# A change to a kernel

A Trainium2 kernel in raw Bass. Each change is traced through the code before it is run; then its result is given, and at the end why.

## The inputs

From the reference program:

~~~python
kernel_name = 'mk_gnn_resnorm_d2_gnn_r8_1fa59f'
~~~

The reference program's inputs, by name, type and shape:

~~~text
x: float32 [6250, 128]
src: int32 [100000]
dst: int32 [100000]
edge_attr_128: float32 [100000, 128]
edge_weight: float32 [100000]
L0_gnn_W1: float32 [128, 128]
L0_gnn_b1: float32 [128]
L0_gnn_W2: float32 [128, 128]
L0_gnn_b2: float32 [128]
L1_gnn_fc_w: float32 [128, 128]
L1_gnn_fc_r_w: float32 [128, 128]
L1_gnn_attn_w: float32 [1, 384]
L1_gnn_loop_w: float32 [128, 128]
~~~

## The kernel

This version passes the check below. Parts that the changes do not touch are left out, as marked.

~~~python
import concourse.bass as bass
from concourse import mybir
from contextlib import ExitStack
FP32 = mybir.dt.float32
BF16 = mybir.dt.bfloat16
I32 = mybir.dt.int32
ALU = mybir.AluOpType
ACT = mybir.ActivationFunctionType
AX = mybir.AxisListType
N, E, D = 6250, 100000, 128
P = 128
W = 128
GT = 8
GE = GT * P
G = -(-E // GE)
T = G * GT
EB = -(-T // P)
TP = EB * P
HG = G // 2
UG = 14
IT = G // UG
RG = 7
RTN = G // RG
RT = RG * GT
BACK = (0, 1, 2, 0, 1, 2, 3)
NBACK = max(BACK) + 1
RHS = (0, 1, 2, 3, 4) * 2 + (0, 1, 2, 3)
NRH = max(RHS) + 1
RS = RG + NBACK + NRH - 2
CREDIT = 16
NB = -(-N // P)
NC = 7
NCH = NB // NC
NLAST = N - (NB - 1) * P
NA = NB * P + W
FT = E // P
REST = FT - (EB - 1) * P
FR = E - FT * P
LP, LW = 125, 800
FAR = float(1 << 20)
BIG = 1.0e30
EPS = 1.0e-5
SLOPE = 0.01
assert G * GE == T * P and IT * UG == G and 2 * RG == UG and HG == RG * IT and TP - T >= RT and NCH * NC == NB and LP * LW == E
def build(nc, x, src, dst, edge_attr, edge_weight, W1, b1, W2, b2, fc_w, fc_r_w, attn_w, loop_w, out):
    ctx = ExitStack()
    with ctx:
        def sb(name, shape, dt=FP32):
            return ctx.enter_context(nc.sbuf_tensor(name, shape, dt))
        def sem(name):
            return ctx.enter_context(nc.semaphore(name))
        def scratch(name, shape, dt=FP32):
            return nc.dram_tensor(name, shape, dt).ap()
        parked_d = scratch("parked_d", (HG, P, GT * D))
        h1_d = scratch("h1_d", (NB * P, D))
        x2_d = scratch("x2_d", (NB * P, D))
# ... lines 57 to 72 left out
        acc = sb("acc", [P, 2, NA])
        rows = acc[:, 1, 0:NB * D].rearrange("p (b d) -> p b d", d=D)
# ... lines 75 to 87 left out
        prod = acc[:, 1, 5500:5500 + GT * NB].rearrange("p (t a) -> p t a", a=NB)
# ... lines 89 to 101 left out
        base_row = sb("base_row", [1, EB * 16], I32)
        stage = sb("stage", [P, 2, RT], I32)
        ring = sb("ring", [P, RS, GT, D])
        S = sb("S", [P, 2, GT, W])
        SH = S[:, :, :, :].bitcast(BF16)
        ewS = sb("ewS", [P, 2, GT, 3], BF16)
        xsb = sb("xsb", [P, NB, D])
        x2T = sb("x2T", [P, NA])
        deg3 = x2T[0:3, :]
        dinv = sb("dinv", [P, NB])
# ... lines 112 to 120 left out
        w1 = sb("w1", [P, D])
        w2 = sb("w2", [P, D])
        aw3 = sb("aw3", [3, D])
        awT = sb("awT", [P, 3])
        fcwT = sb("fcwT", [P, D])
        fcrwT = sb("fcrwT", [P, D])
        wz = sb("wz", [P, D])
        v01 = sb("v01", [P, 2])
        v2B = sb("v2B", [P, D])
        b1B = sb("b1B", [P, D])
        b2B = sb("b2B", [P, D])
        bst = sb("bst", [P, NC, 6])
        mv = sb("mv", [P, NC, 2])
        sd = sb("sd", [P, NC])
        rs = sb("rs", [P, NC])
        epsc = sb("epsc", [P, 1])
        selC = ewC
        ends = 6 * LW
# ... lines 139 to 141 left out
        ps = [ctx.enter_context(nc.psum_tensor(f"ps{k}", [P, 512], FP32)) for k in range(8)]
        sems = {}
        def s(name):
            if name not in sems:
                sems[name] = sem(name)
            return sems[name]
# ... lines 148 to 156 left out
        def summed_by(p, n):
            return CREDIT + p * G + n
        def group(p, it, j):
            if p == 1:
                return it * UG + j, j % RG
            pair, fresh = divmod(j, 2)
            return it * RG + (pair + HG * fresh), pair if fresh else RG + BACK[pair % RG]
        def last_use(seq, j):
            return next(d for d in range(1, len(seq) + 1) if seq[(j - d) % len(seq)] == seq[j])
        def ecols(q, n=GT):
            return bass.ds(q * GT, n)
        def erows(ap, first, n):
            return ap[first * P:(first + n) * P].rearrange("(t p) -> t p", p=P)
        @block.sync
        def _(sp):
# ... lines 172 to 197 left out
            sp.dma_start(baseB[:, :], basef_d.rearrange("(a g) -> a g", a=1).broadcast_to([P, EB * 16])
                         ).then_inc(s("base_loaded"), 16)
            sp.dma_start(base_row[:, :], basei_d.rearrange("(a g) -> a g", a=1)).then_inc(s("base_loaded"), 16)
            sp.wait_ge(s("lo_made"), 1)
            sp.dma_start(lo_d.rearrange("(b t p) -> t b p", t=P, p=P), loH[:, :, :]).then_inc(s("lo_stored"), 16)
            sp.wait_ge(s("rank_rows"), 2)
            sp.dma_start(rank_d.rearrange("(b t p) -> t b p", t=P, p=P), loH[:, :, :]).then_inc(s("lo_stored"), 16)
            def store_chunks(table, made, stored, rows=rows):
                with sp.Fori(0, NCH) as c:
                    sp.wait_ge(made, c + 1)
                    sp.dma_start(table[bass.ds(c * NC * P, NC * P), :].rearrange("(b p) d -> p b d", p=P),
                                 rows[:, bass.ds(c * NC, NC), :]).then_inc(stored, 16)
            def park(r):
                with sp.Fori(0, RG) as t:
                    for j in range(RG):
                        sp.wait_ge(gathered[j], t * (16 * GT) + 16 * GT * (2 * r * RTN + 1))
                        sp.dma_start(parked_d[bass.ds(t * RG + j, 1), :, :].rearrange("a p n -> (a p) n"),
                                     ring[:, j, :, :]).then_inc(parked[j], 16)
                for j in range(RG):
                    sp.wait_ge(parked[j], 16 * RG * (r + 1))
            def reload(p, t, j):
                sp.wait_ge(s("summed"), t * UG + (summed_by(p, 1) + 2 * (j - last_use(BACK, j))))
                sp.dma_start(ring[:, RG + BACK[j], :, :], parked_d[bass.ds(t * RG + j, 1), :, :].rearrange("a p n -> (a p) n")
                             ).then_inc(reloaded[j], 16)
# ... lines 222 to 225 left out
            def rh_rows(q, n=GT):
                return edge_attr[bass.ds(q * GE, n * P), :].rearrange("(t p) d -> p t d", p=P)
            def load_last_rh(tile, loaded, tails):
                sp.dma_start(tile[0:FR, FT - (G - 1) * GT, :], edge_attr[FT * P:E, :]).then_inc(s("tail_loaded"), 16)
                sp.wait_ge(s("tail_loaded"), 16 * tails)
                sp.dma_start(tile[:, 0:FT - (G - 1) * GT, :], rh_rows(G - 1, FT - (G - 1) * GT)).then_inc(loaded, 16)
            store_chunks(h1_d, s("h1_made"), s("h1_stored"))
            for j in range(2):
                sp.wait_ge(lo_loaded[j], 16 * (G // 2 + 1))
            for j in range(2):
# ... lines 236 to 241 left out
            sp.dma_start(rh[:, 0], rh_rows(G - 2)).then_inc(rh_loaded[0], 16)
            sp.wait_ge(s("rh_dotted"), G - 2)
            load_last_rh(rh[:, 1], rh_loaded[1], 1)
            store_chunks(x2_d, s("x2_made"), s("x2_stored"), xsb)
            park(1)
            sp.wait_ge(s("selected"), 2 * G + 1)
            for j in range(2):
                sp.wait_ge(lo_loaded[j], 16 * (G + 2))
                sp.wait_ge(rank_loaded[j], 16 * (G // 2 + 1))
            def load_pair(t, j, last=False):
                reload(2, t, j)
                for h in range(2):
                    n = 2 * j + h
                    q, _ = group(2, t, n)
                    sp.wait_ge(s("summed"), t * UG + (summed_by(2, 1) + n - last_use(RHS, n)))
                    if last and h:
                        load_last_rh(rhv[RHS[n]], rh2_loaded[n], 2)
                    else:
                        sp.dma_start(rhv[RHS[n]], rh_rows(q)).then_inc(rh2_loaded[n], 16)
# ... lines 261 to 275 left out
        def _(pool):
            nc.gpsimd.memset(srcR[:, EB - 1, :], 0).then_inc(s("pads_set"), 1)
            nc.gpsimd.memset(dstR[:, EB - 1, :], int(FAR)).then_inc(s("pads_set"), 1)
            nc.gpsimd.memset(ewR[:, EB - 1, :], 0.0).then_inc(s("pads_set"), 1)
            nc.gpsimd.memset(xsb[:, NB - 1, :], 0.0).then_inc(s("pads_set"), 1)
            nc.gpsimd.memset(dprevL[:, 0:LW], -1).then_inc(s("pads_set"), 1)
            nc.gpsimd.memset(dnextL[:, 0:LW], -1).then_inc(s("pads_set"), 1)
            nc.gpsimd.iota(iota_i[:, :], [[1, P]], base=0, channel_multiplier=0).then_inc(s("iota_made"), 1)
            nc.gpsimd.iota(pidx_i[:, :], [[1, 1]], base=0, channel_multiplier=1).then_inc(s("iota_made"), 1)
            nc.gpsimd.memset(acc[:, 0, NB * P:NA], 0.0).then_inc(s("tails_set"), 1)
            nc.gpsimd.memset(x2T[:, :], 0.0).then_inc(s("tails_set"), 1)
            nc.gpsimd.memset(ones_h[:, :], 1.0).then_inc(s("tails_set"), 1)
            nc.gpsimd.memset(ones3[:, :], 1.0).then_inc(s("tails_set"), 1)
            nc.gpsimd.memset(epsc[:, :], EPS).then_inc(s("tails_set"), 1)
            def turn(p, table, t, half, free):
                first = p == 0 and isinstance(t, int)
                pool.wait_ge(s("staged"), t + (p * RTN + 1))
                for j in range(RG):
                    free(j)
                    pool.sem_inc(s("pool_passed"))
                    for k in range(GT):
                        c = j * GT + k
                        pool.indirect_dma_start(
                            ring[:, j, k, :], None, table[:, :],
                            bass.IndirectOffsetOnAxis(ap=stage[:, half, c:c + 1], axis=0)).then_inc(gathered[j], 16)
                    if j == RG // 2:
                        for m in range(RG):
                            if not (isinstance(t, int) and t + p == 0):
                                pool.wait_ge(gathered[m], t * (16 * GT) + 16 * GT * p * RTN)
                        pool.sem_inc(s("pool_passed"))
                        nc.gpsimd.tensor_copy(stage[:, 1 - half, :], srcC[:, bass.ds(t * RT + RT, RT)]).then_inc(s("staged"), 1)
            def parked_pass(p, table):
                r = p // 2
                turn(p, table, 0, 0, lambda j: None)
                with pool.Fori(0, RG // 2) as i:
                    for h in range(2):
                        turn(p, table, i * 2 + (1 + h), 1 - h, lambda j: pool.wait_ge(parked[j], i * 32 + 16 * (r * RG + 1 + h)))
                turn(p, table, RG, 1, lambda j: pool.wait_ge(parked[j], 16 * RG * (r + 1)))
                with pool.Fori(0, RG // 2) as i:
                    for h in range(2):
                        turn(p, table, i * 2 + (RG + 1 + h), h,
                             lambda j: pool.wait_ge(s("summed"), i * (2 * UG) + (summed_by(p, 2 * j + 2) + h * UG)))
            pool.wait_ge(s("src_cols"), 1)
            nc.gpsimd.tensor_copy(stage[:, 0, :], srcC[:, 0:RT]).then_inc(s("staged"), 1)
            parked_pass(0, x)
            pool.wait_ge(s("h1_stored"), 16 * NCH)
            with pool.Fori(0, RTN // 2) as i:
                for h in range(2):
                    turn(1, h1_d, i * 2 + h, h, lambda j: pool.wait_ge(s("summed"), i * UG + (summed_by(1, j + 1) + (h - 1) * RG)))
            nc.gpsimd.memset(s1P, 0.0).then_inc(s("s1_cleared"), 1)
            pool.wait_ge(s("x2_stored"), 16 * NCH)
            parked_pass(2, x2_d)
        @block.tensor
        def _(pe):
            nbatch = 0
            pe.wait_ge(s("ident_made"), 1)
            def rows_to_cols(tile, ready, count):
                nonlocal nbatch
                pe.wait_ge(ready, count)
                for h in range(2):
                    if nbatch >= 2:
# ... lines 337 to 402 left out
            def sum_pass(p):
                with pe.Fori(0, IT) as it:
                    for j in range(UG):
                        _, slot = group(p, 0, j)
                        if p == 1:
                            pe.wait_ge(gathered[slot], it * (2 * 16 * GT) + 16 * GT * (RTN + 1 + j // RG))
                        elif j % 2:
                            pe.wait_ge(gathered[slot], it * (16 * GT) + 16 * GT * (p * RTN + RG + 1))
                        else:
                            pe.wait_ge(reloaded[j // 2], it * 16 + 16 * (p // 2 * IT + 1))
                        pe.wait_ge(s("S_built"), it * UG + (p * (G + 1) + j + 1))
                        for k in range(GT):
                            last = nc.tensor.matmul(ps[2 + j % 2][:, 0:W], ring[:, slot, k, :], S[:, j % 2, k, :],
                                                    start=(k == 0), stop=(k == GT - 1))
                        if p == 2:
                            pe.wait_ge(rh2_loaded[j], it * 16 + 16)
                            for k in range(GT):
                                last = nc.tensor.matmul(ps[2 + j % 2][:, W:2 * W], rhv[RHS[j]][:, k, :], S[:, j % 2, k, :],
                                                        start=(k == 0), stop=(k == GT - 1))
                        last.then_inc(s("summed"), 1)
            sum_pass(0)
            def layer(weight, ready, count, made, evac, turned, psA, rows=rows):
                pe.wait_ge(ready, count)
                for c in range(NCH):
                    for b in range(NC):
                        pe.wait_ge(psA[0], c * NC + (b + 1))
                        nc.tensor.matmul(ps[4 + b % 4][:, 0:D], acc[:, 0, (c * NC + b) * P:(c * NC + b + 1) * P], weight[:, :],
                                         start=True, stop=True).then_inc(psA[1], 1)
                    pe.wait_ge(made, c + 1)
                    for b in range(NC):
                        if b % 4 == 0:
                            pe.wait_ge(evac, c * 2 + (b // 4 + 1))
                        last = nc.tensor.transpose(ps[b // 4][:, (b % 4) * P:(b % 4 + 1) * P],
                                                   rows[:, c * NC + b, :], ident[:, :])
                        if b in (3, NC - 1):
                            last.then_inc(turned, 1)
            layer(w1, s("acc_added"), G + 1, s("h1_made"), s("h1_evac"), s("h1_turned"), (s("l1_free"), s("l1_prod")))
            sum_pass(1)
            layer(w2, s("acc_added"), 2 * G + 2, s("x2_made"), s("x2_evac"), s("x2_turned"), (s("l2_free"), s("l2_prod")), xsb)
            pe.wait_ge(s("x2_evac"), 2 * NCH + 2)
            for b in range(NB):
                last = nc.tensor.matmul(ps[6][:, 2 * b:2 * b + 2], x2T[:, b * P:(b + 1) * P], v01[:, :], start=True, stop=True)
# ... lines 445 to 464 left out
            for n in range(4):
                pe.wait_ge(s("ends_made"), n + 1)
                nc.tensor.transpose(ps[6][0:1, 0:LP], lend[0:LP, 0:1], ident[0:LP, 0:LP])
                nc.tensor.transpose(ps[6][0:1, P:P + LP], lend[0:LP, 1:2], ident[0:LP, 0:LP]).then_inc(s("ends_turned"), 1)
                pe.wait_ge(s("carry_made"), n + 1)
                off = 2 if n % 2 else 0
                nc.tensor.transpose(ps[7][0:LP, 0:1], lcar[0:1, off:off + LP], ident[0:1, 0:1]).then_inc(s("carry_turned"), 1)
            pe.wait_ge(s("alpha_loaded"), 16 * (EB + 1))
            for h in range(2):
                n = min(4, EB - 4 * h)
                for b in range(n):
                    last = nc.tensor.transpose(ps[h][:, b * P:(b + 1) * P], rowF[:, 0, 4 * h + b, :], ident[:, :])
                last.then_inc(s("alpha_turned"), 1)
            sum_pass(2)
            pe.wait_ge(s("acc_added"), 3 * G + 3)
            for c in range(NCH):
                for b in range(NC):
                    pe.wait_ge(s("fin_free"), c * NC + (b + 1))
                    blk = slice((c * NC + b) * P, (c * NC + b + 1) * P)
                    nc.tensor.matmul(ps[4 + b % 4][:, 0:D], acc[:, 0, blk], fcwT[:, :], start=True, stop=False)
                    nc.tensor.matmul(ps[4 + b % 4][:, 0:D], acc[:, 1, blk], fcrwT[:, :], start=False, stop=False)
                    nc.tensor.matmul(ps[4 + b % 4][:, 0:D], x2T[:, blk], wz[:, :], start=False, stop=True
                                     ).then_inc(s("fin_prod"), 1)
        @block.scalar
        def _(act):
            act.wait_ge(s("deg_clamped"), 1)
            nc.scalar.activation(dtmp[:, 0, :], dtmp[:, 0, :], ACT.Sqrt).then_inc(s("deg_root"), 1)
            def evacuate(turned, count, evac, dest, col0, ready=None):
                with act.Fori(0, NCH) as c:
                    for h in range(2):
                        n = 4 if h == 0 else NC - 4
                        act.wait_ge(turned, c * 2 + (h + 1 + count))
                        act.sem_inc(s("act_passed"))
                        nc.scalar.copy(dest[:, bass.ds(c * (NC * P) + h * 4 * P, n * P)], ps[h][:, 0:n * P]
                                       ).then_inc(evac, 1)
            evacuate(s("x1_turned"), 0, s("x1_evac"), acc[:, 0, :], 0)
            def load_lo(r):
                def one(q, j):
                    for dram, tile, loaded in ((lo_d, loB, lo_loaded[j]), (rank_d, rankB, rank_loaded[j]))[:1 + r]:
                        act.dma_start(tile[:, j, :], dram[bass.ds(q * GE, GE)].rearrange("(a n) -> a n", a=1)
                                      .broadcast_to([P, GE])).then_inc(loaded, 16)
                for j in range(2):
                    one(j, j)
                with act.Fori(1, G // 2 + 1) as i:
                    for j in range(2):
                        act.wait_ge(s("onehot_built"), i * 2 + (j - 1 + r * (G + 1)))
                        one(i * 2 + j, j)
            act.wait_ge(s("lo_stored"), 32)
            load_lo(0)
            evacuate(s("h1_turned"), 0, s("h1_evac"), acc[:, 0, :], 0)
            with act.Fori(0, NCH) as c:
                for b in range(NC):
                    act.wait_ge(s("l2_free"), c * NC + (b + 4))
                    nc.scalar.activation(u[:, b, :], u[:, b, :], ACT.Sigmoid).then_inc(s("l2_sigm"), 1)
                act.wait_ge(s("l2_stats"), c + 1)
                nc.scalar.activation(sd[:, :], mv[:, :, 1], ACT.Sqrt, bias=epsc[:, 0:1]).then_inc(s("l2_root"), 1)
                for h in range(2):
                    n = 4 if h == 0 else NC - 4
                    act.wait_ge(s("x2_turned"), c * 2 + (h + 1))
                    act.sem_inc(s("act_passed"))
                    nc.scalar.copy(x2T[:, bass.ds(c * (NC * P) + h * 4 * P, n * P)], ps[h][:, 0:n * P]
                                   ).then_inc(s("x2_evac"), 1)
            act.wait_ge(s("s1_rows"), 1)
            act.dma_start(s1_d[:, :].rearrange("k (a p) -> a k p", p=P), s1rows[:, :, :]).then_inc(s("s1_stored"), 16)
            act.wait_ge(s("s1_stored"), 16)
# ... lines 530 to 543 left out
            act.dma_start(rowF[0:REST, 0, EB - 1, :], erows(al_d, (EB - 1) * P, REST)).then_inc(s("alpha_loaded"), 16)
            act.dma_start(rowF[REST:REST + 1, 0, EB - 1, 0:FR], al_d[FT * P:E].rearrange("(a n) -> a n", a=1)
                         ).then_inc(s("alpha_loaded"), 16)
            with act.Fori(0, NCH) as c:
                act.wait_ge(s("fin_stats"), c + 1)
                nc.scalar.activation(sd[:, :], mv[:, :, 1], ACT.Sqrt, bias=epsc[:, 0:1]).then_inc(s("fin_root"), 1)
        @block.vector
        def _(dve):
            v = nc.vector
            steps = [0]
            def link(ins):
                steps[0] += 1
                ins.then_inc(s("dve_step"), 1)
                dve.wait_ge(s("dve_step"), steps[0])
            dve.wait_ge(s("iota_made"), 2)
# ... lines 559 to 567 left out
            def cols_from(dest):
                for h in range(2):
                    n = min(4, EB - 4 * h) * P
                    ncol[0] += 1
                    dve.wait_ge(s("cols_ready"), ncol[0])
                    last = v.tensor_copy(dest[:, 4 * P * h:4 * P * h + n], ps[(ncol[0] - 1) % 2][:, 0:n])
                    last.then_inc(s("cols_copied"), 1)
# ... lines 575 to 626 left out
            dve.wait_ge(s("tails_set"), 5)
            def deg_onehot(q, slot):
                v.tensor_copy(ewS[:, slot, :, :], ewP[:, ecols(q), :])
                for k in range(GT):
                    last = v.tensor_scalar(SH[:, slot, k, 0:W], iota_h[:, :], rankC[:, bass.ds(q * GT + k, 1)], None, ALU.is_equal)
                last.then_inc(s("deg_onehot"), 1)
            deg_onehot(0, 0)
            dve.sem_inc(s("deg_state"), 1)
            with dve.Fori(0, G // 2) as i:
                for j in range(2):
                    deg_onehot(i * 2 + (j + 1), (j + 1) % 2)
                    b = dve.value_load(base_row[0:1, bass.ds(i * 2 + j, 1)], min_val=0, max_val=N - 1)
                    win = deg3[:, bass.ds(b, W)]
                    dve.wait_ge(s("deg_state"), i * 2 + (j + 1))
                    dve.wait_ge(s("deg_summed"), i * 2 + (j + 1))
                    ins = v.tensor_tensor(win, ps[5 + j][0:3, 0:W], win, ALU.add)
                    ins.then_inc(s("deg_state"), 1)
            dve.wait_ge(s("deg_cols"), 1)
            link(v.tensor_scalar(dinv[:, :], ps[7][:, 0:NB], 1.0, None, ALU.add))
            v.tensor_scalar(dtmp[:, 0, :], dinv[:, :], 1e-30, None, ALU.max).then_inc(s("deg_clamped"), 1)
            link(v.tensor_scalar(dtmp[:, 1, :], dinv[:, :], 0.0, None, ALU.is_gt))
            dve.wait_ge(s("deg_root"), 1)
# ... lines 649 to 657 left out
            def split3(parts, full, tmp):
                link(v.tensor_copy(parts[:, 0, :], full))
                link(v.tensor_tensor(tmp, full, parts[:, 0, :], ALU.subtract))
                link(v.tensor_copy(parts[:, 1, :], tmp))
                link(v.tensor_tensor(tmp, tmp, parts[:, 1, :], ALU.subtract))
                v.tensor_copy(parts[:, 2, :], tmp).then_inc(s("tables_split"), 1)
            def onehots(r, q, i, j):
                dve.wait_ge(lo_loaded[j], i * 16 + 16 * (r * (G // 2 + 1) + 1))
                last = v.tensor_scalar(ohL[:, j, :], loB[:, j, :], pidx[:, 0:1], None, ALU.is_equal)
                if r:
                    dve.wait_ge(rank_loaded[j], i * 16 + 16)
                    last = v.tensor_scalar(ohR[:, j, :], rankB[:, j, :], pidx[:, 0:1], None, ALU.is_equal)
                last.then_inc(s("onehot_built"), 1)
            def lookups(r, dest):
                onehots(r, 0, 0, 0)
                with dve.Fori(0, G // 2) as i:
                    for j in range(2):
# ... lines 675 to 684 left out
                        last.then_inc(s("selected"), 1)
            dve.wait_ge(s("x1_evac"), 2 * NCH + 2)
            split3(tab, dinv[:, :], dtmp[:, 1, :])
            dve.sem_inc(s("selected"), 1)
# ... lines 689 to 691 left out
            def build_S(q, slot, wcols):
                for k in range(GT):
                    col = bass.ds(q * GT + k, 1)
                    last = v.tensor_scalar(S[:, slot, k, :], iota[:, :], rankC[:, col], wcols[:, col], ALU.is_equal, ALU.mult)
                last.then_inc(s("S_built"), 1)
            def edge_pass(p, wcols, extra=None):
                naccs = 2 if p == 2 else 1
                build_S(0, 0, wcols)
                with dve.Fori(0, IT) as it:
                    for j in range(UG):
                        q, _ = group(p, it, j)
                        build_S(group(p, it, j + 1)[0], (j + 1) % 2, wcols)
                        if extra:
                            extra(q, it, j)
                        b = dve.value_load(base_row[0:1, bass.ds(q, 1)], min_val=0, max_val=N - 1)
                        win = acc[:, 0:naccs, bass.ds(b, W)]
                        dve.wait_ge(s("acc_added"), it * UG + (p * (G + 1) + j + 1))
                        dve.wait_ge(s("summed"), it * UG + summed_by(p, j + 1))
                        v.tensor_tensor(win, ps[2 + j % 2][:, 0:naccs * W].rearrange("p (a w) -> p a w", a=naccs), win, ALU.add
                                        ).then_inc(s("acc_added"), 1)
            dve.sem_inc(s("acc_added"), 1)
            edge_pass(0, t2C)
            dve.wait_ge(s("acc_added"), G + 1)
            dve.sem_inc(s("l1_free"), 3)
            dve.sem_inc(s("h1_evac"), 2)
            with dve.Fori(0, NCH) as c:
                for b in range(NC):
                    col = bass.ds(c * NC + b, 1)
                    dve.wait_ge(s("l1_prod"), c * NC + (b + 1))
                    v.scalar_tensor_tensor(u[:, b, :], ps[4 + b % 4][:, 0:D], dinv[:, col], b1B[:, :], ALU.mult, ALU.add
                                           ).then_inc(s("l1_free"), 1)
                for b in range(NC):
                    dve.wait_ge(s("l1_free"), c * NC + (b + 4))
                    last = v.tensor_scalar(rows[:, c * NC + b, :], u[:, b, :], 0.0, dinv[:, bass.ds(c * NC + b, 1)], ALU.max, ALU.mult)
                last.then_inc(s("h1_made"), 1)
            def dots(q, it, j):
                dve.wait_ge(rh_loaded[j % 2], it * (16 * UG // 2) + (16 * (j // 2 + 1)))
                dve.sem_inc(s("dve_passed"))
                for k in range(GT):
                    last = v.scalar_tensor_tensor(rh[:, j % 2, k, :], rh[:, j % 2, k, :], 1.0, v2B[:, :], ALU.mult, ALU.mult,
                                                  accum_out=t2C[:, bass.ds(q * GT + k, 1)])
                last.then_inc(s("rh_dotted"), 1)
            dve.wait_ge(s("h1_evac"), 2 * NCH + 2)
            dve.sem_inc(s("acc_added"), 1)
            edge_pass(1, ewC, dots)
            dve.wait_ge(s("acc_added"), 2 * G + 2)
            dve.sem_inc(s("l2_free"), 3)
            dve.sem_inc(s("x2_evac"), 2)
            dve.wait_ge(s("h1_stored"), 16 * NCH)
            with dve.Fori(0, NCH) as c:
                for b in range(NC):
                    col = bass.ds(c * NC + b, 1)
                    dve.wait_ge(s("l2_prod"), c * NC + (b + 1))
                    v.scalar_tensor_tensor(u[:, b, :], ps[4 + b % 4][:, 0:D], dinv[:, col], b2B[:, :], ALU.mult, ALU.add
                                           ).then_inc(s("l2_free"), 1)
                for b in range(NC):
                    dve.wait_ge(s("l2_sigm"), c * NC + (b + 1))
                    v.tensor_tensor(u[:, b, :], u[:, b, :], xsb[:, c * NC + b, :], ALU.add).then_inc(s("l2_res"), 1)
                for b in range(NC):
                    dve.wait_ge(s("l2_res"), c * NC + (b + 1))
                    v.bn_stats(bst[:, b, :], u[:, b, :]).then_inc(s("l2_bn"), 1)
                dve.wait_ge(s("l2_bn"), c * NC + NC)
                dve.sem_inc(s("dve_passed"))
                for b in range(NC):
                    last = v.bn_aggr(mv[:, b, :], bst[:, b, :])
                last.then_inc(s("l2_stats"), 1)
                dve.wait_ge(s("l2_root"), c + 1)
                v.reciprocal(rs[:, :], sd[:, :]).then_inc(s("l2_rs"), 1)
                dve.wait_ge(s("l2_rs"), c + 1)
                for b in range(NC):
                    last = v.tensor_scalar(xsb[:, c * NC + b, :], u[:, b, :], mv[:, b, 0:1], rs[:, b:b + 1], ALU.subtract, ALU.mult)
                last.then_inc(s("x2_made"), 1)
            dve.wait_ge(s("scores"), 1)
            score = ps[6][:, 0:2 * NB].rearrange("p (b k) -> p b k", k=2)
# ... lines 766 to 806 left out
            run_scan(tL, mL, penN[:, :], ALU.add, ALU.max, -BIG, True)
            v.tensor_tensor(eL, eL, tL, ALU.subtract).then_inc(s("e_shifted"), 1)
            dve.wait_ge(s("e_exp"), 1)
            run_scan(mL, eL, sameL[:, :], ALU.mult, ALU.add, 0.0, False)
            run_scan(tL, mL, penN[:, :], ALU.add, ALU.max, -BIG, True)
            link(v.reciprocal(tL, tL))
            link(v.memset(rowF[:, 0, EB - 1, :], 0.0))
            v.tensor_tensor(mL, eL, tL, ALU.mult).then_inc(s("alpha_made"), 1)
            for h in range(2):
                n = min(4, EB - 4 * h) * P
                dve.wait_ge(s("alpha_turned"), h + 1)
                link(v.tensor_copy(eC[:, 4 * P * h:4 * P * h + n], ps[h][:, 0:n]))
            v.memset(acc[:, :, :], 0.0).then_inc(s("acc_added"), 1)
            edge_pass(2, eC)
            dve.wait_ge(s("acc_added"), 3 * G + 3)
            dve.sem_inc(s("fin_free"), 3)
            dve.sem_inc(s("out_made"), 1)
            with dve.Fori(0, NCH) as c:
                dve.wait_ge(s("out_made"), c + 1)
                for b in range(NC):
                    dve.wait_ge(s("fin_prod"), c * NC + (b + 1))
                    v.scalar_tensor_tensor(u[:, b, :], ps[4 + b % 4][:, 0:D], 0.0, xsb[:, c * NC + b, :], ALU.max, ALU.add
                                           ).then_inc(s("fin_free"), 1)
                for b in range(NC):
                    dve.wait_ge(s("fin_free"), c * NC + (b + 4))
                    v.bn_stats(bst[:, b, :], u[:, b, :]).then_inc(s("fin_bn"), 1)
                dve.wait_ge(s("fin_bn"), c * NC + NC)
                dve.sem_inc(s("dve_passed"))
                for b in range(NC):
                    last = v.bn_aggr(mv[:, b, :], bst[:, b, :])
                last.then_inc(s("fin_stats"), 1)
                dve.wait_ge(s("fin_root"), c + 1)
                v.reciprocal(rs[:, :], sd[:, :]).then_inc(s("fin_rs"), 1)
                dve.wait_ge(s("fin_rs"), c + 1)
                for b in range(NC):
                    last = v.tensor_scalar(xsb[:, c * NC + b, :], u[:, b, :], mv[:, b, 0:1], rs[:, b:b + 1], ALU.subtract, ALU.mult)
                last.then_inc(s("out_made"), 1)
_INS = ['x', 'src', 'dst', 'edge_attr_128', 'edge_weight', 'L0_gnn_W1', 'L0_gnn_b1', 'L0_gnn_W2', 'L0_gnn_b2', 'L1_gnn_fc_w', 'L1_gnn_fc_r_w', 'L1_gnn_attn_w', 'L1_gnn_loop_w']
_OUTS = [((6250, 128), 'float32')]
def kernel(**inputs):
    import numpy as _np
    import concourse.bacc as _bacc
    from concourse import mybir as _mybir
    from concourse.bass_utils import run_bass_kernel_spmd as _run
    nc = _bacc.Bacc("TRN2", target_bir_lowering=False, num_devices=1)
    arrays, args = {}, []
    for name in _INS:
        a = _np.ascontiguousarray(inputs[name])
        arrays[f"in_{name}_dram"] = a
        args.append(nc.dram_tensor(f"in_{name}_dram", a.shape, _mybir.dt.from_np(a.dtype), kind="ExternalInput").ap())
    for i, (shape, dtype) in enumerate(_OUTS):
        dt = _mybir.dt.from_np(_np.dtype(dtype))
        args.append(nc.dram_tensor(f"out_{i}_dram", shape, dt, kind="ExternalOutput").ap())
    build(nc, *args)
    r = _run(nc, [arrays], core_ids=[0])
    got = tuple(r.results[0][f"out_{i}_dram"] for i in range(len(_OUTS)))
    return got[0]
~~~

## The check

Each version is built for the chip and then run in the instruction-level simulator with its race detector on. The run must end, and the outputs must be finite and agree with the reference within bounds. A version can fail by a data race, a semaphore race, a deadlock, NaN or inf, wrong values, a read of memory that it has not written, or a refusal by the build. The simulator fills memory that was never written with NaN and refuses most reads of bytes that still belong to an earlier tile.

## Change 1, to the kernel above

~~~diff
--- before.py
+++ after.py
@@ -7,6 +7,7 @@
 ALU = mybir.AluOpType
 ACT = mybir.ActivationFunctionType
 AX = mybir.AxisListType
+DVE = mybir.EngineType.DVE
 N, E, D = 6250, 100000, 128
 P = 128
 W = 128
@@ -31,6 +32,9 @@
 NB = -(-N // P)
 NC = 7
 NCH = NB // NC
+NV = 4
+FB = 3 * NC
+OUTB = (0, 1, 4, 5, 6, 7)
 NLAST = N - (NB - 1) * P
 NA = NB * P + W
 FT = E // P
@@ -129,10 +133,13 @@
         v2B = sb("v2B", [P, D])
         b1B = sb("b1B", [P, D])
         b2B = sb("b2B", [P, D])
-        bst = sb("bst", [P, NC, 6])
-        mv = sb("mv", [P, NC, 2])
-        sd = sb("sd", [P, NC])
-        rs = sb("rs", [P, NC])
+        bst = sb("bst", [P, NB, 6])
+        mv = sb("mv", [P, NB, 2])
+        sd = sb("sd", [P, NB])
+        rs = sb("rs", [P, NB])
+        nmr = sb("nmr", [P, NB])
+        pre1 = rows
+        pre2 = ring[:, :, :, :].rearrange("p s t d -> p (s t) d")[:, 0:NB, :]
         epsc = sb("epsc", [P, 1])
         selC = ewC
         ends = 6 * LW
@@ -163,6 +170,12 @@
             return it * RG + (pair + HG * fresh), pair if fresh else RG + BACK[pair % RG]
         def last_use(seq, j):
             return next(d for d in range(1, len(seq) + 1) if seq[(j - d) % len(seq)] == seq[j])
+        def out_bank(r):
+            return ps[OUTB[r % len(OUTB)]][:, r // len(OUTB) * P:(r // len(OUTB) + 1) * P]
+        def bases(eng, q, n):
+            _, regs = nc.values_load_multi_w_load_instructions(base_row[0:1, bass.ds(q, n)], engines=(eng,),
+                                                               min_val=0, max_val=N - 1)
+            return regs
         def ecols(q, n=GT):
             return bass.ds(q * GT, n)
         def erows(ap, first, n):
@@ -204,7 +217,8 @@
             sp.dma_start(rank_d.rearrange("(b t p) -> t b p", t=P, p=P), loH[:, :, :]).then_inc(s("lo_stored"), 16)
             def store_chunks(table, made, stored, rows=rows):
                 with sp.Fori(0, NCH) as c:
-                    sp.wait_ge(made, c + 1)
+                    for m in made:
+                        sp.wait_ge(m, c + 1)
                     sp.dma_start(table[bass.ds(c * NC * P, NC * P), :].rearrange("(b p) d -> p b d", p=P),
                                  rows[:, bass.ds(c * NC, NC), :]).then_inc(stored, 16)
             def park(r):
@@ -229,7 +243,7 @@
                 sp.dma_start(tile[0:FR, FT - (G - 1) * GT, :], edge_attr[FT * P:E, :]).then_inc(s("tail_loaded"), 16)
                 sp.wait_ge(s("tail_loaded"), 16 * tails)
                 sp.dma_start(tile[:, 0:FT - (G - 1) * GT, :], rh_rows(G - 1, FT - (G - 1) * GT)).then_inc(loaded, 16)
-            store_chunks(h1_d, s("h1_made"), s("h1_stored"))
+            store_chunks(h1_d, [s("h1_made")], s("h1_stored"))
             for j in range(2):
                 sp.wait_ge(lo_loaded[j], 16 * (G // 2 + 1))
             for j in range(2):
@@ -242,7 +256,7 @@
             sp.dma_start(rh[:, 0], rh_rows(G - 2)).then_inc(rh_loaded[0], 16)
             sp.wait_ge(s("rh_dotted"), G - 2)
             load_last_rh(rh[:, 1], rh_loaded[1], 1)
-            store_chunks(x2_d, s("x2_made"), s("x2_stored"), xsb)
+            store_chunks(x2_d, [s("x2_made"), s("x2_made_act")], s("x2_stored"), xsb)
             park(1)
             sp.wait_ge(s("selected"), 2 * G + 1)
             for j in range(2):
@@ -322,6 +336,14 @@
             with pool.Fori(0, RTN // 2) as i:
                 for h in range(2):
                     turn(1, h1_d, i * 2 + h, h, lambda j: pool.wait_ge(s("summed"), i * UG + (summed_by(1, j + 1) + (h - 1) * RG)))
+            with pool.Fori(0, NCH) as c:
+                for b in range(NC):
+                    pool.wait_ge(s("l2_sigm"), c * NC + (b + 1))
+                    pool.sem_inc(s("pool_passed"))
+                    nc.gpsimd.tensor_tensor(pre1[:, c * NC + b, :], pre1[:, c * NC + b, :], xsb[:, c * NC + b, :], ALU.add
+                                            ).then_inc(s("l2_res"), 1)
+            pool.wait_ge(s("x2_made"), NCH)
+            pool.wait_ge(s("x2_made_act"), NCH)
             nc.gpsimd.memset(s1P, 0.0).then_inc(s("s1_cleared"), 1)
             pool.wait_ge(s("x2_stored"), 16 * NCH)
             parked_pass(2, x2_d)
@@ -421,14 +443,15 @@
                                                         start=(k == 0), stop=(k == GT - 1))
                         last.then_inc(s("summed"), 1)
             sum_pass(0)
-            def layer(weight, ready, count, made, evac, turned, psA, rows=rows):
+            def layer(weight, ready, count, made, evac, turned, free, prod, rows=rows):
                 pe.wait_ge(ready, count)
+                for b in range(NB):
+                    pe.wait_ge(free, b + 1)
+                    nc.tensor.matmul(ps[4 + b % NC % 4][:, 0:D], acc[:, 0, b * P:(b + 1) * P], weight[:, :],
+                                     start=True, stop=True).then_inc(prod, 1)
                 for c in range(NCH):
-                    for b in range(NC):
-                        pe.wait_ge(psA[0], c * NC + (b + 1))
-                        nc.tensor.matmul(ps[4 + b % 4][:, 0:D], acc[:, 0, (c * NC + b) * P:(c * NC + b + 1) * P], weight[:, :],
-                                         start=True, stop=True).then_inc(psA[1], 1)
-                    pe.wait_ge(made, c + 1)
+                    for m in made:
+                        pe.wait_ge(m, c + 1)
                     for b in range(NC):
                         if b % 4 == 0:
                             pe.wait_ge(evac, c * 2 + (b // 4 + 1))
@@ -436,9 +459,10 @@
                                                    rows[:, c * NC + b, :], ident[:, :])
                         if b in (3, NC - 1):
                             last.then_inc(turned, 1)
-            layer(w1, s("acc_added"), G + 1, s("h1_made"), s("h1_evac"), s("h1_turned"), (s("l1_free"), s("l1_prod")))
+            layer(w1, s("acc_added"), G + 1, [s("h1_made")], s("h1_evac"), s("h1_turned"), s("l1_free"), s("l1_prod"))
             sum_pass(1)
-            layer(w2, s("acc_added"), 2 * G + 2, s("x2_made"), s("x2_evac"), s("x2_turned"), (s("l2_free"), s("l2_prod")), xsb)
+            layer(w2, s("acc_added"), 2 * G + 2, [s("x2_made"), s("x2_made_act")],
+                  s("x2_evac"), s("x2_turned"), s("l2_free"), s("l2_prod"), xsb)
             pe.wait_ge(s("x2_evac"), 2 * NCH + 2)
             for b in range(NB):
                 last = nc.tensor.matmul(ps[6][:, 2 * b:2 * b + 2], x2T[:, b * P:(b + 1) * P], v01[:, :], start=True, stop=True)
@@ -477,14 +501,14 @@
                 last.then_inc(s("alpha_turned"), 1)
             sum_pass(2)
             pe.wait_ge(s("acc_added"), 3 * G + 3)
-            for c in range(NCH):
-                for b in range(NC):
-                    pe.wait_ge(s("fin_free"), c * NC + (b + 1))
-                    blk = slice((c * NC + b) * P, (c * NC + b + 1) * P)
-                    nc.tensor.matmul(ps[4 + b % 4][:, 0:D], acc[:, 0, blk], fcwT[:, :], start=True, stop=False)
-                    nc.tensor.matmul(ps[4 + b % 4][:, 0:D], acc[:, 1, blk], fcrwT[:, :], start=False, stop=False)
-                    nc.tensor.matmul(ps[4 + b % 4][:, 0:D], x2T[:, blk], wz[:, :], start=False, stop=True
-                                     ).then_inc(s("fin_prod"), 1)
+            for b in range(NB):
+                bank, blk = out_bank(b % FB), slice(b * P, (b + 1) * P)
+                before = [a for a in range(b) if a % FB % len(OUTB) == b % FB % len(OUTB)]
+                if before:
+                    pe.wait_ge(s("fin_free"), before[-1] + 1)
+                nc.tensor.matmul(bank, x2T[:, blk], wz[:, :], start=True, stop=False)
+                nc.tensor.matmul(bank, acc[:, 0, blk], fcwT[:, :], start=False, stop=False)
+                nc.tensor.matmul(bank, acc[:, 1, blk], fcrwT[:, :], start=False, stop=True).then_inc(s("fin_prod"), 1)
         @block.scalar
         def _(act):
             act.wait_ge(s("deg_clamped"), 1)
@@ -511,19 +535,30 @@
                         one(i * 2 + j, j)
             act.wait_ge(s("lo_stored"), 32)
             load_lo(0)
+            with act.Fori(0, NCH) as c:
+                for b in range(NC):
+                    act.wait_ge(s("l1_free"), c * NC + (b + 4))
+                    act.sem_inc(s("act_passed"))
+                    last = nc.scalar.activation(rows[:, c * NC + b, :], u[:, b, :], ACT.Relu, scale=dinv[:, bass.ds(c * NC + b, 1)])
+                    last.then_inc(s("u_free"), 1)
+                act.wait_ge(s("u_free"), c * NC + 2 * NC)
+                act.sem_inc(s("h1_made"), 1)
             evacuate(s("h1_turned"), 0, s("h1_evac"), acc[:, 0, :], 0)
             with act.Fori(0, NCH) as c:
                 for b in range(NC):
                     act.wait_ge(s("l2_free"), c * NC + (b + 4))
-                    nc.scalar.activation(u[:, b, :], u[:, b, :], ACT.Sigmoid).then_inc(s("l2_sigm"), 1)
-                act.wait_ge(s("l2_stats"), c + 1)
-                nc.scalar.activation(sd[:, :], mv[:, :, 1], ACT.Sqrt, bias=epsc[:, 0:1]).then_inc(s("l2_root"), 1)
-                for h in range(2):
-                    n = 4 if h == 0 else NC - 4
-                    act.wait_ge(s("x2_turned"), c * 2 + (h + 1))
                     act.sem_inc(s("act_passed"))
-                    nc.scalar.copy(x2T[:, bass.ds(c * (NC * P) + h * 4 * P, n * P)], ps[h][:, 0:n * P]
-                                   ).then_inc(s("x2_evac"), 1)
+                    nc.scalar.activation(pre1[:, c * NC + b, :], pre1[:, c * NC + b, :], ACT.Sigmoid).then_inc(s("l2_sigm"), 1)
+            act.wait_ge(s("l2_stats"), 1)
+            nc.scalar.activation(sd[:, :], mv[:, :, 1], ACT.Sqrt, bias=epsc[:, 0:1]).then_inc(s("l2_root"), 1)
+            act.wait_ge(s("l2_rs"), 1)
+            with act.Fori(0, NCH) as c:
+                for b in range(NV, NC):
+                    col = bass.ds(c * NC + b, 1)
+                    last = nc.scalar.activation(xsb[:, c * NC + b, :], pre1[:, c * NC + b, :], ACT.Identity,
+                                                scale=rs[:, col], bias=nmr[:, col])
+                last.then_inc(s("x2_made_act"), 1)
+            evacuate(s("x2_turned"), 0, s("x2_evac"), x2T[:, :], 0)
             act.wait_ge(s("s1_rows"), 1)
             act.dma_start(s1_d[:, :].rearrange("k (a p) -> a k p", p=P), s1rows[:, :, :]).then_inc(s("s1_stored"), 16)
             act.wait_ge(s("s1_stored"), 16)
@@ -544,9 +579,22 @@
             act.dma_start(rowF[0:REST, 0, EB - 1, :], erows(al_d, (EB - 1) * P, REST)).then_inc(s("alpha_loaded"), 16)
             act.dma_start(rowF[REST:REST + 1, 0, EB - 1, 0:FR], al_d[FT * P:E].rearrange("(a n) -> a n", a=1)
                          ).then_inc(s("alpha_loaded"), 16)
-            with act.Fori(0, NCH) as c:
+            def out_rows(c, part):
+                slots = slice(part * NC, (part + 1) * NC)
                 act.wait_ge(s("fin_stats"), c + 1)
-                nc.scalar.activation(sd[:, :], mv[:, :, 1], ACT.Sqrt, bias=epsc[:, 0:1]).then_inc(s("fin_root"), 1)
+                act.sem_inc(s("act_passed"))
+                nc.scalar.activation(sd[:, slots], mv[:, slots, 1], ACT.Sqrt, bias=epsc[:, 0:1]).then_inc(s("fin_root"), 1)
+                act.wait_ge(s("fin_rs"), c + 1)
+                act.sem_inc(s("act_passed"))
+                for b in range(NC):
+                    r = part * NC + b
+                    last = nc.scalar.activation(xsb[:, c * NC + b, :], pre2[:, c * NC + b, :], ACT.Identity,
+                                                scale=rs[:, r:r + 1], bias=nmr[:, r:r + 1])
+                last.then_inc(s("out_made"), 1)
+            with act.Fori(0, NCH // 3) as i:
+                for part in range(3):
+                    out_rows(i * 3 + part, part)
+            out_rows(NCH - 1, 0)
         @block.vector
         def _(dve):
             v = nc.vector
@@ -632,15 +680,14 @@
                 last.then_inc(s("deg_onehot"), 1)
             deg_onehot(0, 0)
             dve.sem_inc(s("deg_state"), 1)
-            with dve.Fori(0, G // 2) as i:
-                for j in range(2):
-                    deg_onehot(i * 2 + (j + 1), (j + 1) % 2)
-                    b = dve.value_load(base_row[0:1, bass.ds(i * 2 + j, 1)], min_val=0, max_val=N - 1)
-                    win = deg3[:, bass.ds(b, W)]
-                    dve.wait_ge(s("deg_state"), i * 2 + (j + 1))
-                    dve.wait_ge(s("deg_summed"), i * 2 + (j + 1))
-                    ins = v.tensor_tensor(win, ps[5 + j][0:3, 0:W], win, ALU.add)
-                    ins.then_inc(s("deg_state"), 1)
+            with dve.Fori(0, IT) as it:
+                first = bases(DVE, it * UG, UG)
+                for j in range(UG):
+                    deg_onehot(it * UG + (j + 1), (j + 1) % 2)
+                    win = deg3[:, bass.ds(first[j], W)]
+                    dve.wait_ge(s("deg_state"), it * UG + (j + 1))
+                    dve.wait_ge(s("deg_summed"), it * UG + (j + 1))
+                    v.tensor_tensor(win, ps[5 + j % 2][0:3, 0:W], win, ALU.add).then_inc(s("deg_state"), 1)
             dve.wait_ge(s("deg_cols"), 1)
             link(v.tensor_scalar(dinv[:, :], ps[7][:, 0:NB], 1.0, None, ALU.add))
             v.tensor_scalar(dtmp[:, 0, :], dinv[:, :], 1e-30, None, ALU.max).then_inc(s("deg_clamped"), 1)
@@ -698,13 +745,17 @@
                 naccs = 2 if p == 2 else 1
                 build_S(0, 0, wcols)
                 with dve.Fori(0, IT) as it:
+                    if p == 1:
+                        first = bases(DVE, it * UG, UG)
+                    else:
+                        halves = bases(DVE, it * RG, RG), bases(DVE, it * RG + HG, RG)
+                        first = [halves[j % 2][j // 2] for j in range(UG)]
                     for j in range(UG):
                         q, _ = group(p, it, j)
                         build_S(group(p, it, j + 1)[0], (j + 1) % 2, wcols)
                         if extra:
                             extra(q, it, j)
-                        b = dve.value_load(base_row[0:1, bass.ds(q, 1)], min_val=0, max_val=N - 1)
-                        win = acc[:, 0:naccs, bass.ds(b, W)]
+                        win = acc[:, 0:naccs, bass.ds(first[j], W)]
                         dve.wait_ge(s("acc_added"), it * UG + (p * (G + 1) + j + 1))
                         dve.wait_ge(s("summed"), it * UG + summed_by(p, j + 1))
                         v.tensor_tensor(win, ps[2 + j % 2][:, 0:naccs * W].rearrange("p (a w) -> p a w", a=naccs), win, ALU.add
@@ -714,16 +765,14 @@
             dve.wait_ge(s("acc_added"), G + 1)
             dve.sem_inc(s("l1_free"), 3)
             dve.sem_inc(s("h1_evac"), 2)
+            dve.sem_inc(s("u_free"), NC)
             with dve.Fori(0, NCH) as c:
                 for b in range(NC):
                     col = bass.ds(c * NC + b, 1)
                     dve.wait_ge(s("l1_prod"), c * NC + (b + 1))
+                    dve.wait_ge(s("u_free"), c * NC + (b + 1))
                     v.scalar_tensor_tensor(u[:, b, :], ps[4 + b % 4][:, 0:D], dinv[:, col], b1B[:, :], ALU.mult, ALU.add
                                            ).then_inc(s("l1_free"), 1)
-                for b in range(NC):
-                    dve.wait_ge(s("l1_free"), c * NC + (b + 4))
-                    last = v.tensor_scalar(rows[:, c * NC + b, :], u[:, b, :], 0.0, dinv[:, bass.ds(c * NC + b, 1)], ALU.max, ALU.mult)
-                last.then_inc(s("h1_made"), 1)
             def dots(q, it, j):
                 dve.wait_ge(rh_loaded[j % 2], it * (16 * UG // 2) + (16 * (j // 2 + 1)))
                 dve.sem_inc(s("dve_passed"))
@@ -742,24 +791,25 @@
                 for b in range(NC):
                     col = bass.ds(c * NC + b, 1)
                     dve.wait_ge(s("l2_prod"), c * NC + (b + 1))
-                    v.scalar_tensor_tensor(u[:, b, :], ps[4 + b % 4][:, 0:D], dinv[:, col], b2B[:, :], ALU.mult, ALU.add
+                    v.scalar_tensor_tensor(pre1[:, c * NC + b, :], ps[4 + b % 4][:, 0:D], dinv[:, col], b2B[:, :], ALU.mult, ALU.add
                                            ).then_inc(s("l2_free"), 1)
-                for b in range(NC):
-                    dve.wait_ge(s("l2_sigm"), c * NC + (b + 1))
-                    v.tensor_tensor(u[:, b, :], u[:, b, :], xsb[:, c * NC + b, :], ALU.add).then_inc(s("l2_res"), 1)
+            with dve.Fori(0, NCH) as c:
                 for b in range(NC):
                     dve.wait_ge(s("l2_res"), c * NC + (b + 1))
-                    v.bn_stats(bst[:, b, :], u[:, b, :]).then_inc(s("l2_bn"), 1)
-                dve.wait_ge(s("l2_bn"), c * NC + NC)
-                dve.sem_inc(s("dve_passed"))
-                for b in range(NC):
-                    last = v.bn_aggr(mv[:, b, :], bst[:, b, :])
-                last.then_inc(s("l2_stats"), 1)
-                dve.wait_ge(s("l2_root"), c + 1)
-                v.reciprocal(rs[:, :], sd[:, :]).then_inc(s("l2_rs"), 1)
-                dve.wait_ge(s("l2_rs"), c + 1)
-                for b in range(NC):
-                    last = v.tensor_scalar(xsb[:, c * NC + b, :], u[:, b, :], mv[:, b, 0:1], rs[:, b:b + 1], ALU.subtract, ALU.mult)
+                    dve.sem_inc(s("dve_passed"))
+                    v.bn_stats(bst[:, bass.ds(c * NC + b, 1), :].rearrange("p a k -> p (a k)"), pre1[:, c * NC + b, :]).then_inc(s("l2_bn"), 1)
+            dve.wait_ge(s("l2_bn"), NB)
+            for b in range(NB):
+                last = v.bn_aggr(mv[:, b, :], bst[:, b, :])
+            last.then_inc(s("l2_stats"), 1)
+            dve.wait_ge(s("l2_root"), 1)
+            link(v.reciprocal(rs[:, :], sd[:, :]))
+            v.scalar_tensor_tensor(nmr[:, :], mv[:, :, 0], -1.0, rs[:, :], ALU.mult, ALU.mult).then_inc(s("l2_rs"), 1)
+            with dve.Fori(0, NCH) as c:
+                for b in range(NV):
+                    col = bass.ds(c * NC + b, 1)
+                    last = v.tensor_scalar(xsb[:, c * NC + b, :], pre1[:, c * NC + b, :], mv[:, bass.ds(c * NC + b, 1), 0],
+                                           rs[:, col], ALU.subtract, ALU.mult)
                 last.then_inc(s("x2_made"), 1)
             dve.wait_ge(s("scores"), 1)
             score = ps[6][:, 0:2 * NB].rearrange("p (b k) -> p b k", k=2)
@@ -819,28 +869,39 @@
             v.memset(acc[:, :, :], 0.0).then_inc(s("acc_added"), 1)
             edge_pass(2, eC)
             dve.wait_ge(s("acc_added"), 3 * G + 3)
-            dve.sem_inc(s("fin_free"), 3)
             dve.sem_inc(s("out_made"), 1)
-            with dve.Fori(0, NCH) as c:
-                dve.wait_ge(s("out_made"), c + 1)
+            def out_sums(c, part):
                 for b in range(NC):
+                    r = part * NC + b
                     dve.wait_ge(s("fin_prod"), c * NC + (b + 1))
-                    v.scalar_tensor_tensor(u[:, b, :], ps[4 + b % 4][:, 0:D], 0.0, xsb[:, c * NC + b, :], ALU.max, ALU.add
-                                           ).then_inc(s("fin_free"), 1)
-                for b in range(NC):
-                    dve.wait_ge(s("fin_free"), c * NC + (b + 4))
-                    v.bn_stats(bst[:, b, :], u[:, b, :]).then_inc(s("fin_bn"), 1)
+                    v.scalar_tensor_tensor(pre2[:, c * NC + b, :], out_bank(r), 0.0,
+                                           xsb[:, c * NC + b, :], ALU.max, ALU.add).then_inc(s("fin_free"), 1)
+            def out_stats(c, part):
+                slots = range(part * NC, (part + 1) * NC)
+                for b, r in enumerate(slots):
+                    dve.wait_ge(s("fin_free"), c * NC + (b + 1))
+                    dve.sem_inc(s("dve_passed"))
+                    v.bn_stats(bst[:, r, :], pre2[:, c * NC + b, :]).then_inc(s("fin_bn"), 1)
                 dve.wait_ge(s("fin_bn"), c * NC + NC)
                 dve.sem_inc(s("dve_passed"))
-                for b in range(NC):
-                    last = v.bn_aggr(mv[:, b, :], bst[:, b, :])
+                for r in slots:
+                    last = v.bn_aggr(mv[:, r, :], bst[:, r, :])
                 last.then_inc(s("fin_stats"), 1)
+            def out_scale(c, part):
+                slots = slice(part * NC, (part + 1) * NC)
                 dve.wait_ge(s("fin_root"), c + 1)
-                v.reciprocal(rs[:, :], sd[:, :]).then_inc(s("fin_rs"), 1)
-                dve.wait_ge(s("fin_rs"), c + 1)
-                for b in range(NC):
-                    last = v.tensor_scalar(xsb[:, c * NC + b, :], u[:, b, :], mv[:, b, 0:1], rs[:, b:b + 1], ALU.subtract, ALU.mult)
-                last.then_inc(s("out_made"), 1)
+                dve.sem_inc(s("dve_passed"))
+                v.reciprocal(rs[:, slots], sd[:, slots]).then_inc(s("fin_recip"), 1)
+                dve.wait_ge(s("fin_recip"), c + 1)
+                v.scalar_tensor_tensor(nmr[:, slots], mv[:, slots, 0], -1.0, rs[:, slots], ALU.mult, ALU.mult).then_inc(s("fin_rs"), 1)
+            out_sums(0, 0)
+            out_stats(0, 0)
+            with dve.Fori(0, NCH // 3) as i:
+                for part in range(3):
+                    out_sums(i * 3 + (part + 1), (part + 1) % 3)
+                    out_scale(i * 3 + part, part)
+                    out_stats(i * 3 + (part + 1), (part + 1) % 3)
+            out_scale(NCH - 1, 0)
 _INS = ['x', 'src', 'dst', 'edge_attr_128', 'edge_weight', 'L0_gnn_W1', 'L0_gnn_b1', 'L0_gnn_W2', 'L0_gnn_b2', 'L1_gnn_fc_w', 'L1_gnn_fc_r_w', 'L1_gnn_attn_w', 'L1_gnn_loop_w']
 _OUTS = [((6250, 128), 'float32')]
 def kernel(**inputs):
~~~

### Trace

1. The hunks, in order.
   - Constants: `DVE`, NV=4, FB=21, and OUTB naming six banks.
   - `bst`, `mv`, `sd`, `rs` grow from 7 to 49 slots and `nmr` is new. `pre1` views `acc[:,1]`; `pre2` views the first 49 tiles of `ring`.
   - Helpers `out_bank` and `bases` are added.
   - SP: `store_chunks` waits on a list of semaphores.
   - Pool: residual add on `pre1`, then waits on `x2_made` and `x2_made_act` before `s1P`.
   - PE: `layer` issues all 49 products before the transposes; the final products use six banks.
   - ScalarE: layer 1 Relu, whole-layer sigmoid, part of the x2 scaling, all output rows.
   - VectorE: batched base loads, `u_free`, split layer 2, pipelined final stage.

2. Constants: G=98, IT=7, UG=14, NB=49, NCH=7, NC=7. The statistics grow by 1008+336+168+168+196 = 1876 bytes per partition. Several tensor declarations are left out, so no total can be formed. `ring` has 14*8=112 tiles, and `pre2` takes 49 of them (slots 0..6), in bounds.

3. Do the batched bases match the groups? In pass 1, `first[j]` is entry it*14+j, which is q. In passes 0 and 2, j=5, it=2 gives q = 14+2+49 = 65, and `halves[1][2]` is entry 14+49+2 = 65. The last reads end at 84+14 = 98 and 42+49+7 = 98, inside 112. The degree loop covers 7*14 = 98 groups as before; UG is even, so slot and bank parity carry over the back edge. Fourteen live registers is new pressure; the Trainium skill does not give a register count, and nothing printed shows a refusal.

4. Layer 1 products. `l1_free` starts at 3. Product b waits for b+1, so sums 0..b-3 are done. Bank is 4+(b%7)%4. b=7 uses bank 4, last used by b=4, drained. b=8 and b=9 reuse the banks of 5 and 6, also drained. b=10 reuses the bank of 3, and b=48 (bank 6) that of 44. No PE write meets a VectorE read in one bank.

5. `u` reuse. `u_free` starts at 7. VectorE at c=1, b=0 waits for 8, the first Relu. The Relu at c, b waits `l1_free` >= 7c+b+4, exactly its own sum. `h1_made` rises after `u_free` >= 7c+14, so all Relus of the chunk have landed. Could ScalarE's increments arrive before the seed? No: each needs a sum that VectorE issues after `dve.sem_inc(s("u_free"), NC)`. Relu(dinv*u) equals max(u,0)*dinv, as dinv is an inverse root masked by `is_gt`, so not negative; its final lines are left out.

6. Deadlock in layer 1? ScalarE first finishes `load_lo(0)`, fed by lookups before pass 0. PE products depend only on `l1_free`. VectorE depends on PE and Relu, Relu on VectorE's earlier sum. Transposes follow, and evacuation starts after the last Relu. `h1_evac` is seeded with 2, so the first two transposed batches proceed. Evacuation overwrites `acc[:,0]` only after every product, since PE runs matmuls in order. No cycle.

7. Layer 2 writes `pre1` over h1. SP's reads close with `dve.wait_ge(s("h1_stored"), 16 * NCH)`; PE's transposes close with the `h1_evac` wait before pass 1. The chain is sum, `l2_free`, sigmoid, `l2_sigm`, Pool add, `l2_res`, `bn_stats`. The seed 3 matches `c * NC + (b + 4)`; the last sigmoid wants 52 = 3+49. Pool touches only SBUF, in place and per partition, so the Q7 core warning about partitions written by another core does not apply.

8. Layer 2 statistics. `bn_aggr` waits `l2_bn` >= 49, then one `l2_stats`, one `l2_root`. `link` closes reciprocal to `nmr`; it stands outside any loop, so its Python count is right. VectorE waits nothing between `nmr` and its scaling, but that scaling reads `rs` and `mv`, both closed. ScalarE waits `l2_rs` for `nmr`.

9. Does writing x2 into `xsb` hit Pool's residual reads? VectorE waited every `l2_res`, and ScalarE is behind it through `l2_stats`. Blocks 0..3 are VectorE's, 4..6 ScalarE's, all seven covered. SP and PE wait for both semaphores. mean subtraction and rs*x+nmr agree.

10. Pool's later `memset(s1P)` may lie in `acc[:,1]`; its declaration is left out. Both x2 semaphores at NCH show every `pre1` reader done. VectorE's later work follows `scores`, which follows `x2_evac` and thus both kinds of scaling.

11. Final products. `acc_added` reaches 3G+3 after memset and three passes, and banks 0, 1 were drained by the linked `eC` copies. b=6 shares bank 0 with b=0 and waits for 1. b=18 waits for 13. b=21 has r=0; its predecessor in bank 0 is 18, so it waits for 19. b=24 (r=3) waits for 16. Each bank is empty before `start=True`, so clearing its bits over the whole bank (the Trainium skill's PSUM page) destroys no open group. The highest column is 3*128+128 = 512, one bank.

12. `fin_free` lost its seed of 3; are all users changed? PE uses `before[-1] + 1` and VectorE uses `c * NC + (b + 1)`. Both fit zero. For chunk c the slot is (c%3)*7+b; loop trip i=1, part=2 gives c=6, part 0, agreeing with b%21 at 42.

13. `pre2` over `ring`. The last gathers are waited by PE at 128*(28+14), and all PE reads close with `summed` and `acc_added`. Reloads go to slots 7..10 only.

14. Rotated statistics. Chunk 3 reuses part 0. VectorE rewrites `rs` after `fin_root` >= 4, from ScalarE's sqrt of chunk 3, behind its seven output activations of chunk 0 in a strict FIFO engine. `mv` of chunk 0 was read by sqrt before `fin_root` >= 1. `sd` is rewritten after `fin_stats` 4, past `fin_recip` 1. `nmr` follows the same chain as `rs`.

15. Final order. VectorE does sums c+1, scale c, stats c+1; ScalarE does sqrt c, rows c, needing `fin_rs` c+1. At c=0 sqrt needs only `fin_stats` 1, given before the loop. PE never needs more than b-2 sums. `out_scale(6,0)` matches `out_rows(6,0)`. Scaled rows overwrite `xsb` chunk c after its sums; `out_made` keeps its seed and one increment per chunk. SP's output loop is left out.

16. No fault is found. The riskiest new access is the reuse of `rs` and `nmr` three chunks later, closed by `dve.wait_ge(s("fin_root"), c + 1)`. What remains is space and register pressure, which the printed lines do not settle. The forecast is a pass.

Verdict before the run: it passes the check (chance of passing: 85 in 100).

### Result

The version passed the check.

## Why change 1 passed

A near version failed with a data race:

~~~text
PsumBankConflict: PSUM bank conflict (core 0): DVE READ(ps4) and the earlier PE WRITE(ps4) both use PSUM bank 4, partitions 0-31, and nothing orders them: the earlier instruction is PE instruction #4069 and engine DVE is only synchronized with PE instructions through #4068.
Prior Instruction I-4311 :  PE Matmult wait:S[l1_free]>=9 out=[dt.float32@ps4_set:[[512, 128], [1, 128]]] in=[dt.float32@w1_set:[[128, 128], [1, 128]], dt.float32@acc_set+1024:[[12800, 128], [1, 128]]] start_tensor_calc=True stop_tensor_calc=True tile_size=(128, 128) tile_position=(0, 0)  update:S[l1_prod]++1
[cut]
~~~

From that version to this one (the hunks that bear on the fault; 3 others are left out):

~~~diff
--- before.py
+++ after.py
@@ -446,5 +448,5 @@
                 for b in range(NB):
                     pe.wait_ge(free, b + 1)
-                    nc.tensor.matmul(ps[4 + b % 4][:, 0:D], acc[:, 0, b * P:(b + 1) * P], weight[:, :],
+                    nc.tensor.matmul(ps[4 + b % NC % 4][:, 0:D], acc[:, 0, b * P:(b + 1) * P], weight[:, :],
                                      start=True, stop=True).then_inc(prod, 1)
                 for c in range(NCH):
~~~

The easiest place to break is layer 1's bank map. PE now counts `b` over all 49 blocks, while VectorE still reads `ps[4 + b % 4]` with `b` counted inside a chunk of 7. `ps[4 + b % NC % 4]` makes the two agree.

The near version wrote `ps[4 + b % 4]`. The message's PE instruction waits `l1_free` >= 9 and reads `acc` at offset 1024 = 8*128, so it is block 8, writing `ps4`. The message does not print the reader's wait. It is likely the sum of block 7 (c=1, b=0): that sum reads `ps4` and waits `l1_prod` >= 8, which fits synchronization through #4068, the product before #4069. Block 7's product had gone to `ps7`.

In the passing version block 7 goes to bank 4 and block 8 to bank 5. With a seed of 3, `l1_free` >= 9 proves sums 0 to 5 done, so block 5 has left bank 5. The Trainium skill's PSUM page gives the rule: two engines must not access one bank and quadrant together, and the hardware does not arbitrate. Layer 2 goes through the same `layer` code. Without the fix VectorE would also read the wrong block's product; that follows from the two formulas, and the message does not report it.

The trace in hindsight. Step 4 decided it. Its bank map and its cases 7, 8, 9, 10 and 48 recount correctly, though it does not quote VectorE's chunk-local `ps[4 + b % 4]`, the other half of the agreement.

Step 6 is false in "PE products depend only on `l1_free`": `layer` first runs `pe.wait_ge(ready, count)`, here `acc_added` >= G+1 = 99. Pass 0 meets that, so its conclusion stands.

Step 16 ranks the `rs` and `nmr` reuse as riskiest; the near run shows the bank map broke first.

The pass settles the doubts about space and registers in steps 2, 3 and 16. Steps 5, 10 and 15 touched left-out lines: the mask of `dinv`, the place of `s1P`, and SP's output loop.

To carry over. When a producer's nested chunk loop is flattened while the consumer keeps chunk-local indices, compute both PSUM bank formulas at the first block past a chunk, then check that the free count proves the bank's previous block was read.
